# A change to a kernel

A Trainium2 kernel in Tile. Each change is traced through the code before it is run; then its result is given, and at the end why.

## The inputs

The reference program's inputs, by name, type and shape:

~~~text
x: float32 [2, 128, 64, 64]
L0_conv_embed_w: float32 [128, 128]
L0_conv_embed_b: float32 [128]
L0_conv_outc_w: float32 [128, 128]
L0_conv_outc_b: float32 [128]
L0_conv_ln_g: float32 [2, 128]
L0_conv_ln_b: float32 [2, 128]
L0_conv_in_w: float32 [2, 512, 128]
L0_conv_conv_w: float32 [2, 256, 1, 4]
L0_conv_conv_b: float32 [2, 256]
L0_conv_xproj_w: float32 [2, 40, 256]
L0_conv_dtproj_w: float32 [2, 256, 8]
L0_conv_dtproj_b: float32 [2, 256]
L0_conv_A_log: float32 [2, 256, 16]
L0_conv_ssm_D: float32 [2, 256]
L0_conv_mout_w: float32 [2, 128, 256]
L0_conv_ffn_w1: float32 [2, 512, 128]
L0_conv_ffn_b1: float32 [2, 512]
L0_conv_ffn_w2: float32 [2, 128, 512]
L0_conv_ffn_b2: float32 [2, 128]
L1_conv_Wq: float32 [128, 128, 3, 3]
L1_conv_bq: float32 [128]
L1_conv_Wk: float32 [128, 128, 3, 3]
L1_conv_bk: float32 [128]
L1_conv_Wv: float32 [128, 128, 3, 3]
L1_conv_bv: float32 [128]
L1_conv_Wo: float32 [128, 128, 1, 1]
L1_conv_bo: float32 [128]
L2_conv_wq: float32 [128, 128]
L2_conv_bq: float32 [128]
L2_conv_wk: float32 [128, 128]
L2_conv_bk: float32 [128]
L2_conv_wv: float32 [128, 128]
L2_conv_bv: float32 [128]
L2_conv_gamma: float32 [1]
L3_conv_conv_w: float32 [4, 128, 128, 3, 3]
L3_conv_conv_b: float32 [4, 128]
L3_conv_attn_in_w: float32 [384, 128]
L3_conv_attn_in_b: float32 [384]
L3_conv_attn_out_w: float32 [128, 128]
L3_conv_attn_out_b: float32 [128]
L3_conv_ln_g: float32 [128]
L3_conv_ln_b: float32 [128]
L3_conv_fus_w: float32 [128, 512]
L3_conv_fus_b: float32 [128]
~~~

## The kernel

This version passes the check below. Parts that the changes do not touch are left out, as marked.

~~~python
from contextlib import ExitStack
import concourse.bass as bass
from concourse import mybir
from concourse._compat import with_exitstack
F32 = mybir.dt.float32
AF = mybir.ActivationFunctionType
ALU = mybir.AluOpType
AX = mybir.AxisListType
PSUM = bass.MemoryType.PSUM
ACT = mybir.EngineType.Activation
B, C, H, W = 2, 128, 64, 64
N = H * W
P = 128
CH = 512
NCH = N // CH
RPC = CH // W
# ... lines 17 to 26 left out
NS = len(SCALES)
# ... lines 28 to 53 left out
def tile_conv_seq(ctx: ExitStack, tc, x, consts, vecs, wemb, wlay, wconv, wdt, wqkv, wsmall, wms, out):
# ... lines 55 to 58 left out
    xt = kp.tile([P, B, H + 2, W + 2], F32, name="xt")
    nc.sync.dma_start(kc, consts)
    nc.sync.dma_start(vec, vecs)
    def xv(b, c):
        return xt[:, b, 1 + c * RPC : 1 + (c + 1) * RPC, 1 : W + 1]
    def rows(ap):
        return ap.rearrange("p (h w) -> p h w", w=W)
    for b in range(B):
# ... lines 67 to 69 left out
        nc.gpsimd.memset(xt[:, b, 1 : H + 1, W + 1 : W + 2], 0.0)
# ... lines 71 to 80 left out
    def pick(row, k, m=P):
        return ident[:k, row : row + 1].to_broadcast([k, m])
    layers, scans = ctx.enter_context(ExitStack()), ctx.enter_context(ExitStack())
    with tc.manual_schedule(), ExitStack() as s:
        wp = layers.enter_context(tc.tile_pool(name="l0w", bufs=1))
        spl = layers.enter_context(tc.tile_pool(name="l0t", bufs=1))
        mm = layers.enter_context(tc.tile_pool(name="l0mm", bufs=2, space=PSUM))
        yp = layers.enter_context(tc.tile_pool(name="l0y", bufs=1, space=PSUM))
        sp = scans.enter_context(tc.tile_pool(name="l0s", bufs=1, side="right"))
# ... lines 90 to 95 left out
        nc.vector.tensor_reduce(sel, ident.rearrange("p (q m) -> p m q", q=4), AX.X, ALU.add)
        fsel = wp.tile([P, 4, 4, 32], F32, name="fsel")
        for g in range(4):
            nc.vector.tensor_copy(fsel[:, g], ident[:, 32 * g : 32 * g + 32].unsqueeze(1).to_broadcast([P, 4, 32]))
# ... lines 100 to 104 left out
        def load_layer(l):
            cw = sp.tile([P, KC + 1, DI], F32, name="cw", tag="h", bufs=5)
            nc.sync.dma_start(cw[:, KC, :], wlay[l][:, :DI])
            nc.sync.dma_start(cw[:, :KC, :].rearrange("p k d -> p (k d)"), wconv[l : l + 1, :].to_broadcast([P, KC * DI]))
# ... lines 109 to 143 left out
        def fold(which):
            g = [raws[which][:, :, k, :] for k in range(3)]
            lo, hi = (sp.tile([P, 3, 3, C], F32, name=n, tag="h", bufs=5) for n in ("ulo", "uhi"))
            tt, ts, stt = nc.vector.tensor_tensor, nc.vector.tensor_scalar, nc.vector.scalar_tensor_tensor
            tt(lo[:, 1], g[0], g[2], ALU.add)
            ts(lo[:, 1], lo[:, 1], -1.0 / 6, None, ALU.mult)
            stt(lo[:, 0], g[1], 1.0 / 6, lo[:, 1], ALU.mult, ALU.add)
            stt(lo[:, 1], g[1], -1.0 / 6, lo[:, 1], ALU.mult, ALU.add)
            stt(hi[:, 0], g[2], 4.0, g[0], ALU.mult, ALU.add)
            ts(hi[:, 0], hi[:, 0], 1.0 / 24, None, ALU.mult)
            stt(lo[:, 2], g[1], -1.0 / 12, hi[:, 0], ALU.mult, ALU.add)
            stt(hi[:, 0], g[1], 1.0 / 12, hi[:, 0], ALU.mult, ALU.add)
            ts(hi[:, 1], g[0], 0.25, None, ALU.mult)
            nc.vector.tensor_copy(hi[:, 2], g[2])
            for k, u in enumerate((lo, hi)):
                nc.sync.dma_start(ufold[which][:, 9 * k : 9 * k + 9, :], u.rearrange("p s y c -> p (s y) c"))
        items = [(b, l, c) for b in range(B) for l in range(NL) for c in range(NCH)]
        NI, NST, NSL = len(items), 8, 32
        st = [{} for _ in items]
        carries = {}
        prev_xn = [None]
        def has(i):
            return 0 <= i < NI
# ... lines 167 to 171 left out
        def mmt(name, p=P):
            return mm.tile([p, CH], F32, name=name, tag="mm")
        def embed(i):
            if items[i][1] == 0:
                st[i]["pe"] = mmt("pe")
                nc.tensor.matmul(st[i]["pe"], lhsT=we[:, 0, :], rhs=tv(i), start=True, stop=True)
        def embed_out(i):
            if items[i][1] == 0:
                nc.scalar.activation(tv(i), rows(st[i].pop("pe")), AF.Identity, bias=v1("embed_b"))
        def ln_centre(w, k, i):
            pc = w["pc", k] = mmt("pc")
            nc.tensor.matmul(pc, lhsT=cm, rhs=tv(i), start=True, stop=True)
        def ln_square(w, k, i):
            if "sq" not in w:
                w["sq"] = spl.tile([P, 2, CH], F32, name="sq", tag="sq")
                w["cen"] = spl.tile([P, 2, CH], F32, name="cen", tag="cen")
            pc = w.pop(("pc", k))
            nc.scalar.activation(w["sq"][:, k, :], pc, AF.Square)
            nc.scalar.copy(w["cen"][:, k, :], pc)
        def ln_var(w, n):
            var = w["var"] = mmt("var", 2)
# ... lines 193 to 195 left out
        def ln_eps(w, n):
            w["ve"] = spl.tile([2, CH], F32, name="ve", tag="ve")
            nc.scalar.activation(w["ve"][:n], w.pop("var")[:n], AF.Identity, bias=eps[:n])
        def ln_rs(w, n):
            w["rs"] = spl.tile([2, CH], F32, name="rs", tag="rs")
            nc.scalar.activation(w["rs"][:n], w["ve"][:n], AF.Ln)
            nc.scalar.activation(w["rs"][:n], w["rs"][:n], AF.Exp, scale=-0.5)
            w["nt"] = spl.tile([2, CH], F32, name="nt", tag="nt")
            nc.scalar.activation(w["nt"][:n], w["rs"][:n], AF.Square)
        def ln_newton(w, n):
            nt = w["nt"][:n]
            nc.gpsimd.tensor_tensor(nt, nt, w["ve"][:n], ALU.mult)
            nc.scalar.activation(nt, nt, AF.Identity, bias=c15[:n], scale=-0.5)
# ... lines 209 to 211 left out
        def ln_spread(w, k, n):
            w["pr", k] = mmt("pr")
            nc.tensor.matmul(w["pr", k], lhsT=pick(k, n), rhs=w["rs"][:n], start=True, stop=True)
        def ln_scale(w, k, i):
            cen = w["cen"][:, k, :]
            nc.vector.scalar_tensor_tensor(cen, cen, vl("ln_g", i), w.pop(("pr", k)), ALU.mult, ALU.mult)
        def ln_shift(w, k, i, second):
# ... lines 219 to 228 left out
            nc.scalar.activation(dst, w["cen"][:, k, :], AF.Identity, bias=vl("ln_b", i))
        def pu_taps(i, j, ks):
            w = st[i]
            if ks[0] == 0:
                if j == 0:
                    w["u"] = sp.tile([P, NJ, CH], F32, name="u", tag="u", bufs=3)
                w["pu"] = mmt("pu")
# ... lines 236 to 240 left out
        def pu_out(i, j):
            nc.scalar.activation(st[i]["u"][:, j, :], st[i].pop("pu"), AF.Identity, bias=vl("conv_b", i, j))
        def pz_mm(i, j):
# ... lines 244 to 246 left out
            st[i]["pz"] = mmt("pz")
            nc.tensor.matmul(st[i]["pz"], lhsT=wl[items[i][1]][:, at : at + P], rhs=st[i]["xn"][:, KC - 1 :], start=True, stop=True)
        def pz_out(i, j):
            nc.scalar.copy(st[i]["z"][:, j, :], st[i].pop("pz"))
# ... lines 251 to 254 left out
        def xproj(i):
            w = st[i]
            pd = w["pd"] = mmt("pd", NX)
# ... lines 258 to 260 left out
        def xproj_out(i):
            st[i]["dbl"] = sp.tile([NX, CH], F32, name="dbl", tag="dbl")
            nc.scalar.copy(st[i]["dbl"], st[i].pop("pd"))
        def spread_bc(i, k):
# ... lines 265 to 269 left out
            for q in range(4):
                src = dr[k * DS + 4 * q : k * DS + 4 * q + 4, :].rearrange("(o m) f -> o (m f)", o=1)
                nc.sync.dma_start(o[32 * q : 32 * q + 32].rearrange("p m f -> p (m f)"), src.to_broadcast([32, 4 * CH]))
        def dtproj(i, j):
            st[i]["pt", j] = mmt("pt")
            nc.tensor.matmul(st[i]["pt", j], lhsT=wd[items[i][1]][:, j * P : (j + 1) * P], rhs=st[i]["dbl"][:R], start=True, stop=True)
        def soft_plus(i):
            w = st[i]
            w["dt"] = sp.tile([P, NJ, CH], F32, name="dt", tag="dt", bufs=2)
            for j in range(NJ):
                nc.scalar.activation(w["dt"][:, j, :], w.pop(("pt", j)), AF.Softplus, bias=vl("dt_b", i, j))
# ... lines 281 to 295 left out
        def times_b(g):
            i, s_ = divmod(g, NST)
            h = st[i]["h", s_] = sp.tile([P, 4, CH], F32, name="h", tag="h", bufs=5)
            pdu = st[i].pop(("pdu", s_))
            nc.vector.tensor_tensor(h, st[i]["bc", 0], pdu.unsqueeze(1).to_broadcast([P, 4, CH]), ALU.mult)
        def decay(t):
# ... lines 302 to 305 left out
            nc.scalar.activation(da, st[i]["dtb", s_], AF.Exp, scale=am[items[i][1]][:, j, gg, m : m + 1])
        def scan(t):
# ... lines 308 to 314 left out
            h, da = st[i]["h", s_], st[i].pop(("da", s_, m))
            nc.vector.tensor_tensor_scan(h[:, m, :], da, h[:, m, :], carries[b, l][:, j, gg, m : m + 1], ALU.mult, ALU.add)
# ... lines 317 to 323 left out
                st[i]["py", j] = yp.tile([P, CH], F32, name="py", tag="y")
# ... lines 325 to 332 left out
        def y_out(i, j):
            u = st[i]["u"][:, j, :]
            nc.vector.scalar_tensor_tensor(u, u, vl("ssm_D", i, j), st[i].pop(("py", j)), ALU.mult, ALU.add)
        def gate(i):
            nc.gpsimd.tensor_tensor(st[i]["z"], st[i]["z"], st[i]["u"], ALU.mult)
        def mix_out(i):
            po = st[i]["po"] = mmt("po")
            for j in range(NJ):
                at = WL_MO + j * P
                nc.tensor.matmul(po, lhsT=wl[items[i][1]][:, at : at + P], rhs=st[i]["z"][:, j, :], start=(j == 0), stop=False)
            nc.tensor.matmul(po, lhsT=ident, rhs=tv(i), start=False, stop=True)
        def mix_add(i):
            nc.scalar.copy(tv(i), rows(st[i].pop("po")))
        def ffn_up(i, f):
            w = st[i]
            if f == 0:
                if i == NI - 1:
# ... lines 350 to 352 left out
            ph = mmt("ph")
# ... lines 354 to 359 left out
        def ffn_down(i, fs):
            if fs[0] == 0:
                st[i]["pf"] = mmt("pf")
# ... lines 363 to 367 left out
        def ffn_add(i):
# ... lines 369 to 372 left out
            nc.scalar.activation(tv(i), rows(st[i].pop("pf")), AF.Identity, bias=vl("ffn_b2", i))
        def out_mm(i):
            if items[i][1] == NL - 1:
                st[i]["po"] = mmt("po2")
                nc.tensor.matmul(st[i]["po"], lhsT=we[:, 1, :], rhs=tv(i), start=True, stop=False)
                nc.tensor.matmul(st[i]["po"], lhsT=ident, rhs=st[i].pop("xr"), start=False, stop=True)
        def out_add(i):
            if items[i][1] == NL - 1:
                nc.scalar.activation(tv(i), rows(st[i].pop("po")), AF.Identity, bias=v1("outc_b"))
            st[i].clear()
        def background(i):
# ... lines 384 to 391 left out
            if has(p):
                at(7, y_out, p, 1), at(7, gate, p)
                at(9, mix_out, p), at(11, mix_add, p)
# ... lines 395 to 430 left out
        NG, NT = NI * NST, NI * NSL
# ... lines 432 to 448 left out
        for i in range(-2, NI):
# ... lines 450 to 452 left out
        todo = background(NI)
        for t_ in range(8):
            slot(NI, todo, t_)
# ... lines 456 to 460 left out
        QG = 256
        NB, NTH = P // 32, N // P // 2
        NU = 8 * N // QG
        LAG = 14
        spa = s.enter_context(tc.tile_pool(name="ata", bufs=1, reuse_waits="tile", side="right"))
# ... lines 466 to 474 left out
        def load(which, half):
            slot = sta["ring"] = (sta.get("ring", -1) + 1) % 3
            where[which, half] = slot
            nc.sync.dma_start(uw[:, slot], ufold[which][:, 9 * half : 9 * half + 9, :])
        dlo = uw[:, 3].rearrange("p a c -> p (a c)").rearrange("p (s y j) -> p s y j", s=4, j=16)
        def inputs(r, cc):
# ... lines 481 to 483 left out
            def x1(k):
                return xt[:, b, 16 * cc : 16 * cc + 18, k : k + W - 3 : 4]
            tt, stt = nc.vector.tensor_tensor, nc.vector.scalar_tensor_tensor
            return [
                lambda: stt(d[0], x1(1), -4.0, x1(3), ALU.mult, ALU.add),
                lambda: stt(d[1], x1(2), -4.0, x1(4), ALU.mult, ALU.add),
                lambda: tt(d[0], d[1], d[0], ALU.subtract),
                lambda: stt(d[1], d[1], 2.0, d[0], ALU.mult, ALU.subtract),
                lambda: tt(d[2], x1(3), x1(1), ALU.subtract),
                lambda: tt(d[3], x1(4), x1(2), ALU.subtract),
                lambda: stt(d[2], d[2], -2.0, d[3], ALU.mult, ALU.add),
                lambda: stt(d[3], d[3], 2.0, d[2], ALU.mult, ALU.subtract),
                lambda: stt(d[4], x1(2), -5.0, x1(4), ALU.mult, ALU.add),
                lambda: stt(d[4], x1(0), 4.0, d[4], ALU.mult, ALU.add),
                lambda: stt(d[5], x1(3), -5.0, x1(5), ALU.mult, ALU.add),
                lambda: stt(d[5], x1(1), 4.0, d[5], ALU.mult, ALU.add),
# ... lines 500 to 518 left out
        def products(which):
            by = products_by(which)
            while True:
                try:
                    next(by)
                except StopIteration as end:
                    return end.value
        def outputs(pa, pb, dst, bias):
            tt, stt = nc.vector.tensor_tensor, nc.vector.scalar_tensor_tensor
            df = spa.tile([P, 2, QG], F32, name="df", tag="df")
            put(df[:, 0, :], pa[:, 0, :], bias)
            nc.scalar.copy(df[:, 1, :], pa[:, 1, :])
            tt(dst[0], df[:, 0, :], pa[:, 2, :], ALU.add)
            tt(dst[2], df[:, 1, :], pa[:, 3, :], ALU.add)
            tt(df, df, pa[:, 2:4, :], ALU.subtract)
            tt(dst[1], dst[2], pb[:, 0, :], ALU.add)
            stt(dst[2], dst[2], 4.0, dst[0], ALU.mult, ALU.add)
            tt(dst[0], dst[0], dst[1], ALU.add)
            stt(dst[1], df[:, 1, :], 2.0, df[:, 0, :], ALU.mult, ALU.add)
            stt(dst[3], df[:, 1, :], 8.0, df[:, 0, :], ALU.mult, ALU.add)
            tt(dst[3], dst[3], pb[:, 1, :], ALU.add)
        def dense(r, which, at, n, ps):
            w = WS_Q + which * C
            rhs = xt[:, runs[r][1], 1 + at // W : 1 + (at + n) // W, 1 : W + 1]
# ... lines 543 to 561 left out
        def turned(cc):
            for i in range(2):
                pt = psa.tile([P, 4, P], F32, name="pvt", tag="acc")
# ... lines 565 to 604 left out
        def exponentials(r, blk):
            scale = 1.0 if runs[r][0] else float(C) ** -0.5
            nm = spa.tile([P, 1], F32, name="nm", tag="nm", bufs=2)
            nc.vector.tensor_reduce(nm, sta["mx"], AX.X, ALU.max)
            nc.vector.tensor_scalar(nm, nm, -scale, None, ALU.mult)
            sm = sta["sm", r, blk] = spa.tile([P, 2], F32, name="sm", tag="sm", bufs=2)
            for hh in range(2):
                sc = sta["sc", r, blk, hh]
                nc.scalar.activation(sc, sc, AF.Exp, bias=nm, scale=scale, accum_out=sm[:, hh : hh + 1])
        def turn(r, blk, hh):
            grp, it = divmod(blk, 2)
            if hh == 0:
# ... lines 617 to 619 left out
                nc.vector.tensor_reduce(rec, sta.pop(("sm", r, blk)), AX.X, ALU.add)
                nc.vector.reciprocal(rec, rec)
            if it == 0:
                sta["pt", r, grp, hh] = sp.tile([P, QG // 32, NTH, 32], F32, name="pt", tag="pt", bufs=4)
            pt = sta["pt", r, grp, hh]
            tr = spa.tile([P, NB, NTH, 32], F32, name="tr", tag="tr", bufs=2)
            nc.vector.transpose(tr, sta.pop(("sc", r, blk, hh)).rearrange("p (t r f) -> p r t f", r=NB, f=32))
# ... lines 627 to 637 left out
        def product(r, u):
            grp, w = divmod(u, 8)
            if w == 0:
                sta["po", r, grp] = psa.tile([P, QG], F32, name="po", tag="acc")
# ... lines 642 to 654 left out
        def xg(r, grp):
            l, b = runs[r]
            if l:
                k = QG // W
                return xt[:, b, 1 + grp * k : 1 + (grp + 1) * k, 1 : W + 1]
            cc, i = divmod(grp, 4)
            return xt[:, b, 1 + 16 * cc : 17 + 16 * cc, 1 + i : W + 1 : 4]
        def divide(r, grp):
            on = sta["on", r, grp] = sp.tile([P, QG], F32, name="on", tag="on")
            nc.vector.tensor_tensor(on, sta.pop(("po", r, grp)), sta.pop(("rb", r, grp)), ALU.mult)
            if runs[r][0]:
                nc.vector.scalar_tensor_tensor(xg(r, grp), rows(on), v1("gamma"), xg(r, grp), ALU.mult, ALU.add)
# ... lines 667 to 670 left out
        def finish(r, grp):
            if not runs[r][0]:
                nc.vector.scalar_tensor_tensor(xg(r, grp), sta.pop(("p2", r, grp)).rearrange("p (h w) -> p h w", w=16), v1("bo1"), xg(r, grp), ALU.add, ALU.add)
# ... lines 674 to 681 left out
        def beginning():
            for which, half in ((0, LO), (0, HI), (1, LO)):
                load(which, half)
# ... lines 685 to 711 left out
        for k in range(8, 2 * NSL):
            if k == NSL:
                todo = background(NI + 1)
            for _ in range(int(beside[k - 8]) if k - 8 < len(beside) else 0):
                next(steps, None)
            slot(NI + k // NSL, todo, k % NSL)
# ... lines 718 to 721 left out
        sp = s.enter_context(tc.tile_pool(name="ats", bufs=1, reuse_waits="tile"))
# ... lines 723 to 768 left out
                elif u == LAG:
                    load(0, LO), load(0, HI)
                    if r == 0:
                        load(1, LO)
            if w == 7:
                in_turn(lambda r, u: finish_mm(r, u // 8), LAG + 9)
            in_turn(product, LAG)
            if w == 7:
                in_turn(lambda r, u: finish(r, u // 8), LAG + 9)
            if w in (3, 7):
                in_turn(lambda r, u: exponentials(r, u // 4), 3)
            if w in (1, 5):
                in_turn(lambda r, u: turn(r, u // 4, 0), 5)
            if w in (3, 7):
                in_turn(lambda r, u: turn(r, u // 4, 1), 7)
            if w == 2:
                in_turn(lambda r, u: diagonals(r, u // 8), 10)
            if w == 3:
                in_turn(lambda r, u: spread(r, u // 8), 11)
            if w == 5:
                in_turn(lambda r, u: divide(r, u // 8), LAG + 7)
            if now < NCC:
                turned(now)
            if r and now < NALL and u == LAG - 1:
                values(r)
    with ExitStack() as s, tc.manual_schedule():
        sp = s.enter_context(tc.tile_pool(name="mss", bufs=1, reuse_waits="tile"))
        mm = s.enter_context(tc.tile_pool(name="msmm", bufs=3, reuse_waits="tile", space=PSUM))
        pac = s.enter_context(tc.tile_pool(name="mspa", bufs=1, reuse_waits="tile", space=PSUM))
        pwp = s.enter_context(tc.tile_pool(name="mspw", bufs=1, reuse_waits="tile", space=PSUM))
        ws = sp.tile([P, NWS - NWA], F32, name="ws")
        nc.sync.dma_start(ws, wsmall[:, NWA:])
        spread = sp.tile([P, NS, P], F32, name="spread")
        spr = sp.tile([P, NS, NH], F32, name="spr")
        nc.vector.tensor_reduce(spr, ident.rearrange("p (s h t) -> p t h s", s=NS, h=NH), AX.X, ALU.add)
        for ti in range(NS):
            src = spr[:, ti, :].unsqueeze(2).to_broadcast([P, NH, HD])
            nc.vector.tensor_copy(spread[:, ti, :].rearrange("p (h d) -> p h d", h=NH), src)
        mean = sp.tile([P, 32], F32, name="mean")
        nc.vector.tensor_scalar(mean, ones[:, :32], 1.0 / P, None, ALU.mult)
        wout = ws[:, WS_OUT : WS_OUT + C]
        wt = sp.tile([P, C], F32, name="wt")
        wc = sp.tile([P, C], F32, name="wc")
        pt = mm.tile([P, CH], F32, name="pwt", tag="mm")
        nc.tensor.transpose(pt[:, :C], wout, ident)
        nc.scalar.copy(wt, pt[:, :C])
        pt = mm.tile([P, CH], F32, name="pwc", tag="mm")
        nc.tensor.matmul(pt[:, :C], lhsT=wt, rhs=cm, start=True, stop=True)
        nc.scalar.copy(wc, pt[:, :C])
        bcen = sp.tile([P, 1], F32, name="bcen")
        pt = mm.tile([P, CH], F32, name="pbc", tag="mm")
        nc.tensor.matmul(pt[:, :1], lhsT=cm, rhs=v1("attn_out_b"), start=True, stop=True)
        nc.scalar.copy(bcen, pt[:, :1])
        wfus = sp.tile([P, NS, C], F32, name="wfus")
        wf = ws[:, WS_FUS : WS_FUS + NS * C].rearrange("p (s c) -> p s c", s=NS)
        nc.vector.tensor_scalar(wfus, wf, v1("ln_g3"), None, ALU.mult)
        bfus = sp.tile([P, 1], F32, name="bfus")
        pt = mm.tile([P, CH], F32, name="pbf", tag="mm")
        for si in range(NS):
            nc.tensor.matmul(pt[:, :1], lhsT=wf[:, si, :], rhs=v1("ln_b3"), start=(si == 0), stop=(si == NS - 1))
        nc.vector.tensor_tensor(bfus, pt[:, :1], v1("fus_b"), ALU.add)
        eps = sp.tile([P, 1], F32, name="eps")
        nc.gpsimd.memset(eps, LN_EPS)
        c15 = sp.tile([P, 1], F32, name="c15")
        nc.gpsimd.memset(c15, 1.5)
        b4 = sp.tile([P, 1], F32, name="b4")
        nc.vector.tensor_scalar(b4, v1("conv_b3", 1), 0.25, None, ALU.mult)
        wgt = {}
        for si in (2, 3):
            wgt[si] = sp.tile([P, SCALES[si]], F32, name=f"wgt{si}")
            for k in range(SCALES[si]):
                w = (k + 0.5) / SCALES[si] - 0.5
                nc.gpsimd.memset(wgt[si][:, k : k + 1], w if w > 0 else w + 1.0)
        items = [(b, c) for b in range(B) for c in range(NCH)]
        NI = len(items)
        st = [{} for _ in items]
        low = {}
        coarse = {}
        def has(i):
            return 0 <= i < NI
# ... lines 849 to 854 stand in the diff
                hh = H // sc_
# ... lines 856 to 866 stand in the diff
            if r0 == 0:
                coarse["fl", si] = sp.tile([P, hh, hh], F32, name=f"fl_{si}", tag=f"fl{si}")
            rn = min(hh, CH // hh)
            pcv = mmt("pcs")[:, : rn * hh]
            xs = coarse["xs", si]
            for tap in range(9):
                dy, dx = divmod(tap, 3)
                nc.tensor.matmul(
                    pcv, lhsT=wm[:, si, tap, :], rhs=xs[:, r0 + dy : r0 + dy + rn, dx : dx + hh], start=(tap == 0), stop=(tap == 8)
                )
            dst = coarse["fl", si][:, r0 : r0 + rn, :]
            src = pcv.rearrange("p (h w) -> p h w", w=hh)
            if si == 1:
# ... lines 880 to 906 stand in the diff
            if not taps:
                return
            if taps[0] == 0:
                st[i]["pf"] = mmt("pf")
            for tap in taps:
                dy, dx = divmod(tap, 3)
                rhs = xt[:, b, c * RPC + dy : (c + 1) * RPC + dy, dx : dx + W]
                nc.tensor.matmul(st[i]["pf"], lhsT=wm[:, 0, tap, :], rhs=rhs, start=(tap == 0), stop=(tap == 8))
        def conv_out(i):
            nc.scalar.activation(st[i]["f"][:, 0, :], st[i].pop("pf"), AF.Identity, bias=v1("conv_b3", 0))
        def features(i):
            b, c = items[i]
            f = st[i]["f"] = sp.tile([P, NS, CH], F32, name="f", tag="f", bufs=3)
            fv, (lo, _) = rows(f[:, 1, :]), low[1]
            for k in range(2):
                far = 4 * c + 2 * k
                nc.gpsimd.tensor_scalar(fv[:, k::2, :], lo[:, 4 * c + 1 : 4 * c + 5, :], 3.0, None, ALU.mult)
                nc.gpsimd.tensor_tensor(fv[:, k::2, :], fv[:, k::2, :], lo[:, far : far + 4, :], ALU.add)
            for si in (2, 3):
                n, h = RPC // SCALES[si], SCALES[si] // 2
                shape = [P, n, h, W]
                fv, (lo, di) = f[:, si, :].rearrange("p (n k w) -> p n k w", n=n, w=W), low[si]
                for k in range(2):
                    half, r = fv[:, :, k * h : (k + 1) * h, :], n * c + k
                    w = wgt[si][:, k * h : (k + 1) * h].unsqueeze(1).unsqueeze(3).to_broadcast(shape)
                    nc.gpsimd.tensor_tensor(half, di[:, r : r + n, :].unsqueeze(2).to_broadcast(shape), w, ALU.mult)
                    nc.gpsimd.tensor_tensor(half, half, lo[:, r : r + n, :].unsqueeze(2).to_broadcast(shape), ALU.add)
        def project(i, m, si):
            pq = mmt("pqkv")
            at = WS_IN + m * C
            nc.tensor.matmul(pq, lhsT=ws[:, at : at + C], rhs=st[i]["f"][:, si, :], start=True, stop=True)
            if m == 1:
                st[i]["k", si] = pq
                return
            name = "qkv"[m]
            if m == 2:
                v = st[i]["v", si] = sp.tile([P, CH], F32, name="v", tag="v", bufs=5)
                nc.scalar.activation(v, pq, AF.Identity, bias=v1("attn_in_b", m))
                return
            if si == 0:
                st[i][name] = sp.tile([P, NS, CH], F32, name=name, tag=name)
            nc.scalar.activation(st[i][name][:, si, :], pq, AF.Identity, bias=v1("attn_in_b", m))
        def product(i, ti):
            pr = st[i]["prod", ti] = sp.tile([P, NS, CH], F32, name="prod", tag="prod", bufs=6)
            k = st[i].pop(("k", ti)).unsqueeze(1).to_broadcast([P, NS, CH])
            nc.vector.scalar_tensor_tensor(pr, k, v1("attn_in_b", 1), st[i]["q"], ALU.add, ALU.mult)
        def scores(i, ti):
            if ti == 0:
                st[i]["psc"] = pac.tile([P, CH], F32, name="psc", tag="acc")
            pr, at = st[i].pop(("prod", ti)), K_HS + P - ti
            for si in range(NS):
                nc.tensor.matmul(
                    st[i]["psc"][32 * si : 32 * si + 32, :], lhsT=kc[:, at : at + 32], rhs=pr[:, si, :],
                    start=(ti == 0), stop=(ti == NS - 1), tile_position=(0, 32 * si),
                )
        G4 = CH // NS
        def soft_max(i):
            tt = st[i]["tt"] = sp.tile([P, CH], F32, name="tt", tag="tt")
            nc.vector.transpose(tt, st[i].pop("psc"))
            tv = tt.rearrange("p (g t) -> p g t", t=NS)
            mx = sp.tile([P, G4], F32, name="mx4", tag="sm4")
            nc.vector.tensor_reduce(mx, tv, AX.X, ALU.max)
            nc.vector.tensor_tensor(tv, tv, mx.unsqueeze(2).to_broadcast([P, G4, NS]), ALU.subtract)
        def soft_exp(i):
            tt = st[i]["tt"]
            nc.scalar.activation(tt, tt, AF.Exp, scale=float(HD) ** -0.5)
        def soft_sum(i):
            tt = st[i].pop("tt")
            tv = tt.rearrange("p (g t) -> p g t", t=NS)
            sm = sp.tile([P, G4], F32, name="sm4", tag="sm4")
            nc.vector.tensor_reduce(sm, tv, AX.X, ALU.add)
            nc.vector.reciprocal(sm, sm)
            nc.vector.tensor_tensor(tv, tv, sm.unsqueeze(2).to_broadcast([P, G4, NS]), ALU.mult)
            st[i]["at"] = sp.tile([P, CH], F32, name="at", tag="at")
            nc.vector.transpose(st[i]["at"], tt)
        def weights(i, ti):
            pw = st[i]["pw"] = pwp.tile([P, NS, CH], F32, name="pw", tag="pw")
            for si in range(NS):
                r = slice(32 * si, 32 * si + 32)
                nc.tensor.matmul(
                    pw[:, si, :], lhsT=spread[r, ti, :], rhs=st[i]["at"][r, :], start=True, stop=True, tile_position=(32 * si, 0)
                )
        def weighted(i, ti):
            o = st[i]["ov", ti] = sp.tile([P, NS, CH], F32, name="ov", tag="prod", bufs=6)
            v = st[i].pop(("v", ti)).unsqueeze(1).to_broadcast([P, NS, CH])
            nc.vector.tensor_tensor(o, v, st[i].pop("pw"), ALU.mult)
        def add_ov(eng, i, a, b):
            o = st[i]["ov", a]
            eng.tensor_tensor(o, o, st[i].pop(("ov", b)), ALU.add)
        def mix_out(i, si):
            w = st[i]
            if si == 0:
                w["cen"] = sp.tile([P, NS, CH], F32, name="cen", tag="cen")
                w["sq"] = sp.tile([P, NS, CH], F32, name="sq", tag="prod", bufs=6)
            po = mmt("po")
            nc.tensor.matmul(po, lhsT=cm, rhs=w["f"][:, si, :], start=True, stop=False)
            nc.tensor.matmul(po, lhsT=wc, rhs=w["ov", 0][:, si, :], start=False, stop=True)
            nc.scalar.activation(w["sq"][:, si, :], po, AF.Square, bias=bcen)
            nc.scalar.activation(w["cen"][:, si, :], po, AF.Identity, bias=bcen)
        def variance(i):
            w = st[i]
            pva = w["pva"] = pac.tile([P, CH], F32, name="pva", tag="acc")
            for si in range(NS):
                nc.tensor.matmul(
                    pva[32 * si : 32 * si + 32, :], lhsT=mean, rhs=w["sq"][:, si, :], start=True, stop=True,
                    tile_position=(0, 32 * si),
                )
            rs = w["rs"] = sp.tile([P, CH], F32, name="rs", tag="rs")
            nc.scalar.activation(rs, pva, AF.Ln, bias=eps)
            nc.scalar.activation(rs, rs, AF.Exp, scale=-0.5)
            w["nt"] = sp.tile([P, CH], F32, name="nt", tag="tt")
            nc.scalar.activation(w["nt"], rs, AF.Square)
        def newton(i):
            w = st[i]
            nc.vector.scalar_tensor_tensor(w["nt"], w.pop("pva"), LN_EPS, w["nt"], ALU.add, ALU.mult)
            nc.scalar.activation(w["nt"], w["nt"], AF.Identity, bias=c15, scale=-0.5)
            nc.vector.tensor_tensor(w["rs"], w["rs"], w["nt"], ALU.mult)
        def factors(i):
            w = st[i]
            prs = w["prs"] = pwp.tile([P, NS, CH], F32, name="prs", tag="pw")
            for si in range(NS):
                r = slice(32 * si, 32 * si + 32)
                nc.tensor.matmul(
                    prs[:, si, :], lhsT=ident[r, 32 * si : 32 * si + 1].to_broadcast([32, P]), rhs=w["rs"][r, :],
                    start=True, stop=True, tile_position=(32 * si, 0),
                )
        def normalise(i):
            w = st[i]
            nc.vector.tensor_tensor(w["cen"], w["cen"], w.pop("prs"), ALU.mult)
# ... lines 1036 to 1042 stand in the diff
                return
            b, c = items[i]
            ot = sp.tile([P, CH], F32, name="ot", tag="ot")
            nc.scalar.activation(ot, w["pfus"], AF.Identity, bias=bfus)
            nc.sync.dma_start(out[b, :, c * RPC : (c + 1) * RPC, :].rearrange("c h w -> c (h w)"), ot)
            w.clear()
        def period(n, extra):
            o, p, m, r = n - 1, n, n + 1, n + 2
            def do(i, f, *a):
                if has(i):
                    f(i, *a)
            def more(k):
                for f, a in extra.get((n, k), ()):
                    f(*a)
            do(r, features)
            do(r, conv, (0, 1))
            for ti in range(NS):
                do(m, product, ti)
                if ti == 0:
                    do(o, normalise)
                do(p, weights, ti)
                if ti + 2 < NS:
                    do(m, project, 1, ti + 2)
                if ti > 0:
                    do(m, scores, ti - 1)
                do(p, weighted, ti)
                if ti == 1 and has(p):
                    add_ov(nc.gpsimd, p, 0, 1)
                if ti == 0:
                    do(o, fuse, range(NS))
                do(r, conv, ((), (2, 3), (4, 5), (6, 7))[ti])
                more(ti)
            do(m, scores, NS - 1)
            if has(p):
                add_ov(nc.vector, p, 2, 3)
                add_ov(nc.vector, p, 0, 2)
            do(m, soft_max)
            do(r, conv, (8,))
            do(r, conv_out)
            for si in range(NS):
                do(m, project, 2, si)
            do(m, soft_exp)
            do(m, soft_sum)
            more(4)
            for si in range(NS):
                do(p, mix_out, si)
            more(5)
            do(p, variance)
            for si in range(NS):
                if si == 2:
# ... lines 1093 to 1116 stand in the diff
        a = a.reshape(-1, P, *a.shape[1:])
        return np.moveaxis(a, 1, 0).reshape(P, -1)
    f = {k[8:] if k.startswith("L0_conv_") else k: np.asarray(v) for k, v in i.items()}
    v = {"embed_b": f["embed_b"], "outc_b": f["outc_b"]}
    for l in range(NL):
        for name, key in (
            ("ln_g", "ln_g"), ("ln_b", "ln_b"), ("conv_b", "conv_b"), ("dt_b", "dtproj_b"), ("ssm_D", "ssm_D"),
            ("ffn_b1", "ffn_b1"), ("ffn_b2", "ffn_b2"), ("A_log", "A_log"),
        ):
            v[f"{name}{l}"] = f[key][l]
    for n in "qkvo":
        v[f"b{n}1"] = f[f"L1_conv_b{n}"]
    for n in "qkv":
        v[f"b{n}2"] = f[f"L2_conv_b{n}"]
    v["gamma"] = np.broadcast_to(f["L2_conv_gamma"], (P,))
    v["conv_b3"] = f["L3_conv_conv_b"].reshape(-1)
    for n in ("attn_in_b", "attn_out_b", "fus_b"):
        v[n] = f["L3_conv_" + n]
    v["ln_g3"], v["ln_b3"] = f["L3_conv_ln_g"], f["L3_conv_ln_b"]
    wlay = np.stack([
        np.concatenate([
            f["in_w"][l].T, cols(f["xproj_w"][l].T), cols(f["mout_w"][l].T), f["ffn_w1"][l].T, cols(f["ffn_w2"][l].T),
        ], axis=1)
        for l in range(NL)
    ])
    wsmall = [f["L1_conv_Wo"][:, :, 0, 0].T] + [f[f"L2_conv_w{n}"].T for n in "qkv"]
    wsmall += [f["L3_conv_attn_in_w"].T, f["L3_conv_attn_out_w"].T, cols(f["L3_conv_fus_w"].T)]
    consts = np.zeros((P, NK), np.float32)
    ch = np.arange(P)
    consts[ch, K_ID + ch] = 1.0
    consts[:, K_CM : K_CM + P] = np.eye(P) - 1.0 / P
    consts[ch, K_HS + P + 4 * (ch // HD)] = 1.0
    consts[:, K_VS + 8] = 1.0 / P
    consts[:, K_ONE : K_ONE + P] = 1.0
    return {
        "x": f["x"],
        "consts": consts,
        "vecs": np.concatenate([cols(v[n]) for n, _ in _VEC], axis=1),
        "wemb": np.stack([f["embed_w"].T, f["outc_w"].T], axis=1),
        "wlay": wlay,
        "wconv": f["conv_w"][:, :, 0, :].transpose(0, 2, 1).reshape(NL, KC * DI),
        "wdt": f["dtproj_w"].transpose(0, 2, 1),
        "wqkv": np.stack([f[f"L1_conv_W{n}"].transpose(1, 2, 3, 0).reshape(C, 9, C) for n in "qkv"], axis=1),
        "wsmall": np.concatenate(wsmall, axis=1),
        "wms": f["L3_conv_conv_w"].transpose(2, 0, 3, 4, 1).reshape(C, NS, 9, C),
    }
_ORDER = ["x", "consts", "vecs", "wemb", "wlay", "wconv", "wdt", "wqkv", "wsmall", "wms"]
def kernel(**inputs):
    import numpy as np
    import concourse.bacc as bacc
    import concourse.tile as tile
    from concourse.bass_utils import run_bass_kernel_spmd as run
    nc = bacc.Bacc("TRN2", target_bir_lowering=False, num_devices=1)
    laid = _layout(inputs)
    arrays, args = {}, []
    for name in _ORDER:
        a = np.ascontiguousarray(laid[name])
        arrays[f"in_{name}"] = a
        args.append(nc.dram_tensor(f"in_{name}", a.shape, mybir.dt.from_np(a.dtype), kind="ExternalInput").ap())
    args.append(nc.dram_tensor("out_0", (B, C, H, W), F32, kind="ExternalOutput").ap())
    with tile.TileContext(nc) as tc:
        tile_conv_seq(tc, *args)
    r = run(nc, [arrays], core_ids=[0])
    return r.results[0]["out_0"]
~~~

## The check

Each version is built for the chip and then run in the instruction-level simulator with its race detector on. The run must end, and the outputs must be finite and agree with the reference within bounds. A version can fail by a data race, a semaphore race, a deadlock, NaN or inf, wrong values, a read of memory that it has not written, or a refusal by the build. The simulator fills memory that was never written with NaN and refuses most reads of bytes that still belong to an earlier tile. Tile gives a tile its slot at its first write; tiles of one tag take their slots in the order in which the code first writes them, while other ready work may be reordered; a deadlock over slots is found when the kernel is built.

## Change 1, to the kernel above

~~~diff
--- before.py
+++ after.py
@@ -849,6 +849,7 @@
         def mmt(name):
             return mm.tile([P, CH], F32, name=name, tag="mm")
         def means(b):
+            eng = nc.gpsimd if b else nc.vector
             prev, off = xt[:, b], 1
             for si in range(1, NS):
                 sc_ = SCALES[si]
@@ -856,11 +857,14 @@
                 t1 = sp.tile([P, 2 * hh, hh], F32, name=f"t1_{si}", tag="prod", bufs=6)
                 sm = sp.tile([P, hh, hh], F32, name=f"sm_{si}", tag=f"fl{si}")
                 e = off + 2 * hh
-                nc.vector.tensor_tensor(t1, prev[:, off:e, off:e:2], prev[:, off:e, off + 1 : e : 2], ALU.add)
-                nc.vector.tensor_tensor(sm, t1[:, 0 : 2 * hh : 2, :], t1[:, 1 : 2 * hh : 2, :], ALU.add)
+                eng.tensor_tensor(t1, prev[:, off:e, off:e:2], prev[:, off:e, off + 1 : e : 2], ALU.add)
+                eng.tensor_tensor(sm, t1[:, 0 : 2 * hh : 2, :], t1[:, 1 : 2 * hh : 2, :], ALU.add)
                 xs = coarse["xs", si] = sp.tile([P, hh + 2, hh + 2], F32, name=f"xs_{si}", tag=f"xs{si}")
                 nc.gpsimd.memset(xs, 0.0)
-                nc.scalar.activation(xs[:, 1 : hh + 1, 1 : hh + 1], sm, AF.Copy, scale=1.0 / (sc_ * sc_))
+                if b:
+                    nc.gpsimd.tensor_scalar(xs[:, 1 : hh + 1, 1 : hh + 1], sm, 1.0 / (sc_ * sc_), None, ALU.mult)
+                else:
+                    nc.scalar.activation(xs[:, 1 : hh + 1, 1 : hh + 1], sm, AF.Copy, scale=1.0 / (sc_ * sc_))
                 prev, off = sm, 0
         def coarse_conv(si, r0):
             hh = H // SCALES[si]
@@ -880,27 +884,34 @@
                 nc.scalar.activation(dst, src, AF.Identity, bias=b4, scale=0.25)
             else:
                 nc.scalar.activation(dst, src, AF.Identity, bias=v1("conv_b3", si))
-        def columns(si):
+        def columns(b, si, part):
+            eng = nc.gpsimd if b else nc.vector
             sc_ = SCALES[si]
             hh, half = H // sc_, sc_ // 2
             fl = coarse["fl", si]
-            df = sp.tile([P, hh, hh - 1], F32, name=f"df_{si}", tag="prod", bufs=6)
-            nc.vector.tensor_tensor(df, fl[:, :, 1:], fl[:, :, : hh - 1], ALU.subtract)
-            lo = sp.tile([P, hh + 2, W], F32, name=f"lo_{si}", tag=f"lo{si}")
-            mid = lo[:, 1 : hh + 1, :]
-            nc.vector.tensor_copy(mid[:, :, :half], fl[:, :, 0:1].to_broadcast([P, hh, half]))
-            nc.vector.tensor_copy(mid[:, :, W - half :], fl[:, :, hh - 1 : hh].to_broadcast([P, hh, half]))
-            for kk in range(half, half + sc_):
-                end = kk + sc_ * (hh - 2) + 1
-                nc.vector.scalar_tensor_tensor(
-                    mid[:, :, kk:end:sc_], df, (kk + 0.5) / sc_ - 0.5, fl[:, :, : hh - 1], ALU.mult, ALU.add
-                )
-            nc.vector.tensor_copy(lo[:, 0, :], lo[:, 1, :])
-            nc.vector.tensor_copy(lo[:, hh + 1, :], lo[:, hh, :])
+            if part == 0:
+                df = coarse["df", si] = sp.tile([P, hh, hh - 1], F32, name=f"df_{si}", tag="prod", bufs=6)
+                eng.tensor_tensor(df, fl[:, :, 1:], fl[:, :, : hh - 1], ALU.subtract)
+                lo = coarse["lo", si] = sp.tile([P, hh + 2, W], F32, name=f"lo_{si}", tag=f"lo{si}")
+                mid = lo[:, 1 : hh + 1, :]
+                eng.tensor_copy(mid[:, :, :half], fl[:, :, 0:1].to_broadcast([P, hh, half]))
+                eng.tensor_copy(mid[:, :, W - half :], fl[:, :, hh - 1 : hh].to_broadcast([P, hh, half]))
+                return
+            lo = coarse["lo", si]
+            if part == 1:
+                mid, df = lo[:, 1 : hh + 1, :], coarse.pop(("df", si))
+                for kk in range(half, half + sc_):
+                    end = kk + sc_ * (hh - 2) + 1
+                    nc.vector.scalar_tensor_tensor(
+                        mid[:, :, kk:end:sc_], df, (kk + 0.5) / sc_ - 0.5, fl[:, :, : hh - 1], ALU.mult, ALU.add
+                    )
+                return
+            eng.tensor_copy(lo[:, 0, :], lo[:, 1, :])
+            eng.tensor_copy(lo[:, hh + 1, :], lo[:, hh, :])
             di = None
             if si > 1:
                 di = sp.tile([P, hh + 1, W], F32, name=f"di_{si}", tag=f"di{si}")
-                nc.vector.tensor_tensor(di, lo[:, 1:, :], lo[:, : hh + 1, :], ALU.subtract)
+                eng.tensor_tensor(di, lo[:, 1:, :], lo[:, : hh + 1, :], ALU.subtract)
             low[si] = lo, di
         def conv(i, taps):
             b, c = items[i]
@@ -1036,7 +1047,7 @@
         def fuse(i, sis):
             w = st[i]
             if sis[0] == 0:
-                w["pfus"] = pac.tile([P, CH], F32, name="pfus", tag="acc")
+                w["pfus"] = mmt("pfus") if i == NI - 2 else pac.tile([P, CH], F32, name="pfus", tag="acc")
             for si in sis:
                 nc.tensor.matmul(w["pfus"], lhsT=wfus[:, si, :], rhs=w["cen"][:, si, :], start=(si == 0), stop=(si == NS - 1))
             if sis[-1] < NS - 1:
@@ -1093,24 +1104,53 @@
                     do(p, newton)
                 do(r, project, 0, si)
             do(r, project, 1, 0)
-            do(p, factors)
+            if p != NI - 2:
+                do(p, factors)
             do(r, project, 1, 1)
             more(6)
+        def ending():
+            o, p = NI - 2, NI - 1
+            for ti in range(NS):
+                weights(p, ti)
+                weighted(p, ti)
+                if ti == 1:
+                    add_ov(nc.gpsimd, p, 0, 1)
+            factors(o)
+            add_ov(nc.vector, p, 2, 3)
+            a, b = st[p]["ov", 0], st[p].pop(("ov", 2))
+            for si in range(NS):
+                nc.vector.tensor_tensor(a[:, si, :], a[:, si, :], b[:, si, :], ALU.add)
+            normalise(o)
+            for si in range(NS):
+                mix_out(p, si)
+            fuse(o, (0, 1))
+            variance(p)
+            fuse(o, (2, 3))
+            newton(p)
+            factors(p)
+            w = st[p]
+            for si in range(NS):
+                nc.vector.tensor_tensor(w["cen"][:, si, :], w["cen"][:, si, :], w["prs"][:, si, :], ALU.mult)
+                fuse(p, (si,))
         means(0)
         for r0 in (0, 16):
             coarse_conv(1, r0)
         coarse_conv(2, 0), coarse_conv(3, 0)
         for si in range(1, NS):
-            columns(si)
+            for part in range(3):
+                columns(0, si, part)
         last = NCH - 3
         extra = {
             (last - 3, 4): [(means, (1,))],
             (last - 2, 1): [(coarse_conv, (1, 0))], (last - 2, 3): [(coarse_conv, (1, 16))],
             (last - 1, 1): [(coarse_conv, (2, 0))], (last - 1, 3): [(coarse_conv, (3, 0))],
-            (last, 4): [(columns, (si,)) for si in range(1, NS)],
+            (last, 3): [(columns, (1, si, 0)) for si in range(1, NS)],
+            (last, 4): [(columns, (1, si, 1)) for si in range(1, NS)],
+            (last, 5): [(columns, (1, si, 2)) for si in range(1, NS)],
         }
-        for n in range(-2, NI + 1):
+        for n in range(-2, NI - 1):
             period(n, extra)
+        ending()
 def _layout(i):
     import numpy as np
     def cols(a):
~~~

### Trace

1. The diff, hunk by hunk.
 - `means`: the pair sums (tags `prod`, `fl{si}`) move to GpSimd for b=1, and the scaled copy into `xs` becomes a GpSimd `tensor_scalar`.
 - `columns(b, si, part)`: one function is split in three. `df` (tag `prod`) and `lo` are kept in `coarse`, and the copies and `di` go to GpSimd for b=1.
 - `fuse`: `pfus` of item NI-2 moves from `pac` tag `acc` to `mm` tag `mm`.
 - `period`: `factors(p)` is skipped for p = NI-2.
 - `ending()`: new. It replaces periods NI-1 and NI, and touches tags `pw`, `prod`, `cen`, `mm`, `acc`, `rs`, `tt`, `ot`.
 - Setup and `extra`: three parts of `columns`; for b=1 they run at marks 3, 4 and 5 of period `last`.

2. `means(1)`. NCH = 4096/512 = 8, so `last` = 5 and `means(1)` runs at (2, 4). The operands are `xt`, `t1`, `sm` and `xs`, all in SBUF, so GpSimd may take them. `xs` is written by `nc.gpsimd.memset(xs, 0.0)` and then its inside by `nc.gpsimd.tensor_scalar(... sm ...)`. Does same-engine order suffice between Q7 cores? Each op keeps its partitions, so core k reads only what core k wrote, and Tile tracks the dependency besides. Nothing wrong here.

3. `columns` for b=0 runs parts 0, 1, 2 in sequence, as the old function did. For b=1, part 0 at (5, 3) writes `df` and the edges of `lo`, part 1 at (5, 4) fills the middle on VectorE, and part 2 at (5, 5) copies rows and forms `di`. `fl` was written by `coarse_conv` in period 4. The middle columns half..W-half are covered by kk from half to half+sc_-1, as before, so part 2 reads written bytes.
   Does the early write of the new `lo` need a slot still read by a later instruction? `lo` has one slot per scale. In period 5, r = 7, and `features(7)`, the last b=0 user, is traced at the start of the period. Item 8 has its features in period 6, after `low[si] = lo, di`. This closes.

4. Tag `prod`, bufs=6, in period 5. First writes go prod0, ov0, prod1, ov1, prod2, ov2, prod3, ov3, then df1, df2, df3. By mark 3, prod0, prod1 and prod2 have had their `scores` traced, and ov1 has been folded into ov0. Live are ov0, ov2, ov3 and prod3, four of six. df1 and df2 take the two free slots; df3 wants the first slot to come free, prod3's or ov3's, if a slot is taken from the free ones, or prod2's if they go round in turn. prod3 is freed by `scores(6, 3)` on PE and ov3 by `add_ov(nc.vector, p, 2, 3)` on VectorE, and both need nothing from the GpSimd `df` writes. In part 1 the `df` tiles are read, and the `sq` of `mix_out(5, 0)` comes later. No cycle arises.

5. `period` up to n = 14. With NI = 16, period 14 has o=13, p=14, m=15. It traces the products, scores, softmax and `v` of 15, and `mix_out(14)`, `variance(14)` and `newton(14)`. `factors(14)` is skipped. So on entry to `ending`, `st[14]["cen"]` holds a live tile, not yet normalised or fused; `st[14]["rs"]` is live; `st[15]` has `at`, four `v`, and `f`. Every name that `ending` uses exists.

6. `ending`, first part: o=14, p=15. `weights(15, 0..3)` and `weighted` use `pw` with one slot, in turn. Then `factors(14)` takes `pw` after `weighted(15, 3)` has read it. `rs` of 14 was finished by `newton(14)`. `normalise(14)` multiplies `cen` of 14 in place. The four ov tiles are summed into `ov`,0. Reads and writes match here.

7. `ending`, second part. The order is
   `normalise(o)`, then `mix_out(p, si)` for si 0..3, then `fuse(o, (0, 1))`, `variance(p)`, `fuse(o, (2, 3))`.
   In `mix_out(15, 0)`: `w["cen"] = sp.tile([P, NS, CH], F32, name="cen", tag="cen")`. There is no `bufs` in this call, and the pool is `tc.tile_pool(name="mss", bufs=1, ...)`. So `cen` has a single slot. Who still holds it? `fuse(14, ...)` reads `rhs=w["cen"][:, si, :]` of item 14, and both fuse calls are traced after all four `mix_out(15, ·)`. In the old period 15, `do(o, normalise)` and `do(o, fuse, range(NS))` stood at ti = 0, ahead of `mix_out(15)`, which is why one slot sufficed there.

8. Does this merely delay, or close a ring? The first write of cen(15) is the ScalarE `nc.scalar.activation(w["cen"][:, 0, :], po, ...)`. It needs cen(14) released, hence all four fuse matmuls of 14 done. Those matmuls write `pfus`, which for i = 14 is `mmt("pfus")`, tag `mm`, bufs=3.
   Counting `mm` first writes in `ending`: po(0), po(1), po(2), po(3), pfus. po(3) needs a slot back; the earliest comes from po(0), whose last reader is exactly the `cen` activation of si 0. po(1) and po(2) also have `cen` activations as readers, behind it on ScalarE. So:
   - cen(15) write waits for fuse(14, 2..3) to have read cen(14);
   - fuse(14) waits for `pfus` to have its slot;
   - `pfus` comes after po(3) in tag `mm`;
   - po(3) waits for a po tile to be read by a cen(15) write.
   Could free reordering escape it? Tiles of one tag get their first writes in code order, so `pfus` cannot pass po(3). Even without the `mm` link, `variance(15)` reads all of `sq` and stands before `fuse(14, (2, 3))`; on PE its matmuls need sq(3), hence po(3).

9. Could the old cen(14) be let go early, at `normalise`? A release depends on all accessors of the tile, the fuse matmuls included. Had the slot been handed over anyway, fuse(14) would read bytes belonging to cen(15). Either reading fails; the slot rule gives the ring.

10. The remaining places, briefly. `rs` of 15 is first written after `factors(14)`; `nt` in tag `tt` after `newton(14)`. In `acc`, pva(15) is read by `newton(15)`, then pfus(15) follows, and pfus(14) stays out of that tag. The per-si `fuse(15, (si,))` keeps start at 0 and stop at 3. None adds a fault.

11. Forecast: the single `cen` slot is wanted by `mix_out(15, 0)` while `fuse(14)`, traced later and behind po(3) in `mm`, still has to read it. The ring holds on every schedule, so the build should report a deadlock over slots before anything runs.

Verdict before the run: it deadlocks (chance of passing: 4 in 100).

### Result

The version deadlocked.

~~~text
DeadlockException: Deadlock detected!
Tile cen_26809 (needed by I-26815, InstActivation from kernel.py::1016) is waiting for a slot of tag 'cen' (without tag= or offset=, a tile's tag is its name) of pool 'mss' (bufs=1); all of that tag's slots are held by cen_26734.
Tile po_26826 (needed by I-26827, InstMatmult from kernel.py::1013) is waiting for a slot of tag 'mm' of pool 'msmm' (bufs=3); all of that tag's slots are held by po_26811, po_26816, po_26821.
If the tiles on a line above must be live at the same time, raise bufs= for their tag or give some of them another tag.
  line 1217, in kernel: with tile.TileContext(nc) as tc:
~~~

## Trying a fix

Steps 7 and 8 found it: cen_26809, wanted by I-26815, is item 15's, and cen_26734 is item 14's. po_26826, wanted by I-26827, is po(3) behind po_26811, po_26816 and po_26821. Item 15 needs separate centred storage; `q`, equally sized, is idle after `product(15, 3)`.

~~~diff
--- before.py
+++ after.py
@@ -1008,5 +1008,5 @@
             w = st[i]
             if si == 0:
-                w["cen"] = sp.tile([P, NS, CH], F32, name="cen", tag="cen")
+                w["cen"] = sp.tile([P, NS, CH], F32, name="cen", tag="q" if i == NI - 1 else "cen")
                 w["sq"] = sp.tile([P, NS, CH], F32, name="sq", tag="prod", bufs=6)
             po = mmt("po")
~~~

The first centred write of item 15 now waits only for the products of item 15, all traced in period 14, so po slots return and `pfus` of item 14 gets one. The `q` and `cen` tiles both have shape [P, NS, CH], so the space total stays the same. In `prod`, four ov tiles and `sq` fit six slots. The remaining risk is a fault in the moved GpSimd work or in the ending that the deadlock hid. Chance of passing: 90 in 100.

The patched version passed the check.

The pass confirms that item 15's centred values in `q` break the ring, so the patch cures the fault; the patched version was not run on a chip. The late `fuse` and `pfus` in `mm` stay. The forecast's "now waits only for the products of item 15" holds for the slot alone: the write also needs its `po` matmuls. Tracing `fuse(o, ...)` before `mix_out` is another place to mend.

## Why change 1 failed

The deciding rule is the stated Tile rule that tiles of one tag are first written in code order, here for `mm`, joined to the single slot of `cen`. Before the change, `do(o, normalise)` and `do(o, fuse, range(NS))` stood at `ti == 0`, ahead of `mix_out`, so the old `cen` had been read out before the new one was written.

On a chip. The build stops while the instructions are being ordered, so no program exists and nothing reaches a chip.

The trace in hindsight. The trace's forecast was right. One detail of step 3 is false: `fl` of scale 1 is written by `coarse_conv` in period 3, at `(last - 2, 1)` and `(last - 2, 3)`, and only those of scales 2 and 3 in period 4. The slip changes nothing, since all three are written before `columns` reads them in period 5.

Steps 7 and 8 decided it.

One point stays open. Step 8's side argument, "Even without the `mm` link", rests on PE work keeping code order and was not run. Step 4 left open which slot the third `df` takes; the patched version keeps that `columns` split and passes, so the split does no harm in the check, though which slot is taken is not shown. The remaining places of step 10 are unchanged and pass.

To carry over. When a drained loop tail is rewritten by hand, look in each tag for readers of the old tile that are traced after the first write that needs its slot. Such a late reader is a fault only where it waits in turn for something behind that write, for example its data, work ahead of it on its engine where `tc.manual_schedule` fixes the order, or, as here, a slot of another tag. Where the late order is wanted, look for a tag of the same size that is already idle in the tail.
